# A change to a kernel

A Trainium2 kernel in raw Bass. Each change is traced through the code before it is run; then its result is given, and at the end why.

## The inputs

The reference program's inputs, by name, type and shape:

~~~text
x: float32 [16, 128, 256]
ctx_512: float32 [16, 128, 64]
L0_attn_conv_w: float32 [8192, 1, 4]
L0_attn_w_qkv: float32 [256, 8192]
L0_attn_w_z: float32 [256, 4096]
L0_attn_w_b: float32 [256, 32]
L0_attn_w_a: float32 [256, 32]
L0_attn_w_out: float32 [4096, 256]
L0_attn_dt_bias: float32 [32]
L0_attn_A_log: float32 [32]
L0_attn_norm_w: float32 [128]
L0_ffn_Wr: float32 [256, 7]
L0_ffn_br: float32 [7]
L0_ffn_gate_bias: float32 [7]
L0_ffn_Wup: float32 [7, 256, 256]
L0_ffn_bup: float32 [7, 256]
L0_ffn_Wgate: float32 [7, 256, 256]
L0_ffn_bgate: float32 [7, 256]
L0_ffn_Wdown: float32 [7, 256, 256]
L0_ffn_bdown: float32 [7, 256]
L0_ffn_Wsu: float32 [256, 256]
L0_ffn_bsu: float32 [256]
L0_ffn_Wsg: float32 [256, 256]
L0_ffn_bsg: float32 [256]
L0_ffn_Wsd: float32 [256, 256]
L0_ffn_bsd: float32 [256]
~~~

## The kernel

This version passes the check below. Parts that the changes do not touch are left out, as marked.

~~~python
import concourse.bass as bass
from concourse import mybir
from contextlib import ExitStack
# ... lines 4 to 12 stand in the diff
C_ONE, C_NW, C_M2, C_MQ, C_M1, C_PH, C_MH = 0, 1, 2, 3, 7, 9, 13
C_NK, C_R2, C_SK, C_NQ, C_SS, C_RR, C_XS = 24, 212, 144, 48, 96, 112, 128
C_DT, C_AL = 144, 176
W_KQ, W_V, W_Z = 0, 512, 1024
Q_BUP, Q_BGT, Q_WR, Q_BR, Q_GB, Q_W8, Q_MK = 0, 16, 32, 48, 56, 64, 72
Q_ST, Q_AG, Q_RS = 96, 192, 224
# ... lines 19 to 25 stand in the diff
cst xt_ps x_raw x_hi x_lo ba_ps ab pos e_ab u_ab ln_u inv_u a_exp sp gcum gcum_sb hj gt_ps gt_sb
hi_kq lo_kq hi_v lo_v hi_z lo_z wo_scaled
kq_proj kq_tap3 kq_conv kq_silu sq nq_mm nq_row nq_tr nq nk r2 rk sk kq_mm bp
dec dec_exp inv
zeros u1 u1_sb t64 t64_sb tt64 tt64_sb u2 u2_sb tt128 tt128_sb
z_mm z_silu v_proj v_tap3 v_conv v_silu v_tr vv d_mm delta o_mm og ss xs rr on on_tr on_T out_mm y_add
# ... lines 32 to 50 left out
def mixed_steps(first, ramp, last, order):
    for b in range(B + 5):
        e0 = 2 * (b - 5)
        for step in (order if b >= RAMP else last if b == RAMP - 1 else ramp if b else first).split():
            kind, i = step[0], int(step[-1]) if step[-1].isdigit() else 0
            back = 2 if kind == "Z" else kind in "SWVETXA"
# ... lines 57 to 92 left out
def decoder_layer(nc, x, ctx_kv, conv_w, w_qkv, w_z, w_b, w_a, w_out, dt_bias, a_log, norm_w,
# ... lines 94 to 101 left out
    with st:
        width = {}
        def sb(name, *dims):
            n = 1
            for d in dims:
                n *= d
            t = st.enter_context(nc.sbuf_tensor(name, [128, n], f32))
            width[name] = n
            return t
        def at(t, off, dims, p0=0, pn=128):
            w = width[t.name]
            return bass.AP(t, p0 * w + off, [[w, pn]] + [list(d) for d in dims])
# ... lines 114 to 116 left out
        def ps(i, off=0, dims=((1, 512),), p0=0, pn=128):
            return at(PS[i], off, dims, p0, pn)
        sem = {k: st.enter_context(nc.semaphore("s_" + k)) for k in SEMS}
        sem_e = [st.enter_context(nc.semaphore(f"s_ld_e{e8}")) for e8 in range(4)]
# ... lines 121 to 125 left out
        scratch = nc.dram_tensor("decay_rows", [HV, B, S], f32).ap()
        x_scr = nc.dram_tensor("x_blocks", [2, 4, 32, 32, 32], f32).ap()
# ... lines 128 to 134 stand in the diff
        WO = sb("WO", 2, 256)
        EB = sb("EB", 3, 2, 4, 128)
        A1 = sb("A1", 2, 4, 128)
        A2 = sb("A2", 2, 4, 128)
        Q2 = sb("Q2", 2, 4, 128)
        SZ = sb("SZ", 2, 4, 2, 128)
        DL = sb("DL", 8, 128)
        X = sb("X", 32, 32)
        TI = sb("TI", 32, 32)
        TM = sb("TM", 1024)
        UT = sb("UT", 256)
# ... lines 146 to 149 left out
        SM = sb("SM", 244)
        PICK = sb("PICK", 63)
        NQR = sb("NQR", 128)
        RK = sb("RK", 32)
        def sbr(name, n, dt=f32r, stack=st):
            t = stack.enter_context(nc.sbuf_tensor(name, [128, n], dt))
            width[name] = n
            return t
        with ExitStack() as first:
            BP = sbr("BP", SLOTS * 2048, f32, stack=first)
            XH, XL = sbr("XH", 4096, stack=first), sbr("XL", 4096, stack=first)
# ... lines 161 to 169 stand in the diff
        def x_part(i):
            return (i % 2) * 2048 + (i // 2) * 512
        full = [[1, 1024]]
        idn = at(IDN, 0, [[1, 128]])
        one = at(SM, C_ONE, [[1, 1]])
        pr8 = range(8)
        def q(off, dims, p0=0, pn=128):
            return at(A1, off, dims, p0, pn)
        def kq_buf(n):
            return A2 if n < 6 and n % 2 else A1
        def z_half(m, i):
            return at(SZ, (m % 2) * 1024 + i * 512, [[1, 512]])
        def slot(n, off, dims, p0=0, pn=128):
            return at(BP, (n % SLOTS) * 2048 + off, dims, p0, pn)
        def on_buf(k):
# ... lines 185 to 194 stand in the diff
            return at(X2, (g % 2) * 2048 + 1024 + off, [[1, n]])
        def u_buf(idx, off, n):
            return at((DL, A2)[idx % 2], off, [[1, n]])
        def u_hi(idx, off, n):
            return at(UW, (idx % 2) * 2048 + off, [[1, n]])
        def u_lo(idx, off, n):
            return at(UW, (idx % 2) * 2048 + 1024 + off, [[1, n]])
        def s_buf(idx, off, n):
            return at(SZ, (idx % 2) * 1024 + off, [[1, n]])
        def we(idx, part, off, n):
            return at(WE, (idx % 4) * 2048 + part * 512 + off, [[1, n]])
        def w_down(idx, off, n):
            return at(EB, 2048 + (idx % 2) * 512 + off, [[1, n]])
        with nc.Block() as block:
            @block.sync
            def _(sp):
# ... lines 211 to 245 left out
                def store_x(n):
# ... lines 247 to 250 left out
                    for c in range(4):
                        sp.dma_start(x_scr[j % 2, c, 8 * g:8 * g + 8].rearrange("i s t -> s i t"),
                                     slot(n, 32 * c, [[256, 8], [1, 32]], 32 * c, 32)).then_inc(sem["st_x"], 16)
                def load_x(j):
                    sp.wait_ge(sem["st_x"], 256 * (j + 1))
                    if j:
                        sp.wait_ge(sem["inv"], INV_OPS * j)
                    sp.dma_start(at(X, 0, full), x_scr[j % 2].rearrange("c i s t -> (c i) (s t)")).then_inc(sem["ld_xb"], 16)
                def store_t(j):
                    sp.wait_ge(sem["inv"], INV_OPS * (j + 1))
                    if j >= 2:
                        sp.wait_ge(sem["ld_tt"], 256 * (j - 1))
                    sp.dma_start(tt_scr[j % 2].rearrange("c i s t -> (c i) (s t)"), at(TI, 0, full)).then_inc(sem["st_t"], 16)
                    sp.wait_ge(sem["tn"], j + 1)
                    if j >= 2:
                        sp.wait_ge(sem["ld_ta"], 192 * (j - 1))
                    sp.dma_start(tn_scr[j % 2].rearrange("c i s t -> (c i) (s t)"), at(TM, 0, full)).then_inc(sem["st_tn"], 16)
                def load_ta(m):
                    j, g = divmod(m, 4)
# ... lines 270 to 276 stand in the diff
                def load_tt(m):
# ... lines 278 to 289 stand in the diff
                    if n >= 3:
                        sp.wait_ge(sem["bp"], 4 * (n - 3) + 4)
# ... lines 292 to 295 left out
                                     ).then_inc(ld_rows[n % 3], 16)
                def load_raw(e8):
# ... lines 298 to 306 stand in the diff
                    sp.dma_start(hl_scr[e8], halves(e8, 0, 2048)).then_inc(st_hl[e8 % 2], 16)
                load_kq(0)
# ... lines 309 to 320 left out
                sp.wait_ge(st_rows[1], 128)
                load_rows(2)
# ... lines 323 to 329 stand in the diff
                        load_x(n // 4 - 1)
                    if 0 <= m < NSTEP and m % 4 == 1 and m // 4 + 1 < HK:
                        load_z(m // 4 + 1)
                    if n % 4 == 1 and n // 4 + 1 < HK:
# ... lines 334 to 349 stand in the diff
                        store_halves(e8)
                        if e8 + 2 < 8:
                            load_raw(e8 + 2)
                    if m == NSTEP - 4:
                        sp.wait_ge(sem["st_t"], 16 * HK)
                        sp.wait_ge(sem["st_tn"], 16 * HK)
                        sp.wait_ge(sem["kq_mm"], 2 * NSTEP)
# ... lines 357 to 369 left out
                sp.wait_ge(sem["o_mm"], 2 * NSTEP)
                for j in range(2):
                    sp.wait_ge(st_hl[j], 64)
                for idx in range(32):
                    e8 = idx % 8
# ... lines 375 to 380 left out
                    sp.dma_start(at(WE, (idx % 4) * 2048, [[1, 2048]]).bitcast(f32), hl_scr[e8]).then_inc(sem_e[idx % 4], 16)
                    if idx >= 2:
                        sp.wait_ge(sem["down"], 2 * (idx - 2) + 2)
                    sp.dma_start(w_down(idx, 0, 512).rearrange("p (k n) -> p k n", k=2),
                                 (wsd if e8 == 7 else wdown[e8]).rearrange("(k p) n -> p k n", p=128)).then_inc(ld_down[idx % 2], 16)
# ... lines 386 to 390 left out
            def _(pool):
# ... lines 392 to 396 left out
                def split_lo(name, off, j):
                    pool.wait_ge(sem["hi_" + name], j + 1)
                    pool.tensor_tensor(at(WL, off, [[1, 512]]), at(WR, off, [[1, 512]]), at(WH, off, [[1, 512]]).bitcast(f32),
                                       ALU.subtract).then_inc(sem["lo_" + name], 1)
# ... lines 401 to 423 left out
                def block_keys(b):
                    pool.wait_ge(sem["x1_T"], 2 * b + 2)
                    if b >= 2:
                        pool.wait_ge(sem["score"], max(N_SCORE[b - 2, i] for i in pr8))
                    elif b == 0:
                        pool.wait_ge(sem["d_mm"], 2 * NSTEP)
# ... lines 430 to 447 left out
                def split_raw_lo(e8):
                    for part in range(2):
                        pool.wait_ge(sem["raw_hi"], 2 * e8 + part + 1)
                        pool.tensor_tensor(halves(e8, part * 1024 + 512, 512).bitcast(f32r), raw(e8, part * 512, 512),
                                           halves(e8, part * 1024, 512), ALU.subtract).then_inc(sem["raw_lo"], 1)
                split_lo("kq", W_KQ, 0)
                decay(0)
                for n in range(NT):
                    m, k = n - LAG3, n - LAG4
                    vn = m + 1
                    s1, s3, sv = n < NSTEP, 0 <= m < NSTEP, 0 <= vn < NSTEP
                    if n % 4 == 3 and EARLY <= n and n + 1 < NSTEP:
                        split_lo("kq", W_KQ, n // 4 + 1)
                    for e8 in SPLITS.get(n, ()):
                        split_raw_lo(e8)
                    if sv and vn % 4 == 3 and vn + 1 < NSTEP:
                        split_lo("v", W_V, vn // 4 + 1)
                    if s3 and m % 4 == 3 and m + 1 < NSTEP:
# ... lines 466 to 473 stand in the diff
                        if n:
                            pool.wait_ge(sem["nq_mm"], n)
                        pool.tensor_tensor(at(Q2, 0, full), at(buf, 0, full), at(buf, 0, full), ALU.mult).then_inc(sem["sq"], 1)
                    if 0 < k < NSTEP and k % 4 == 0:
                        scale_wo(k // 4)
                    if EARLY - 1 <= n and n + 2 < NSTEP:
                        decay(n + 2)
                    if n == 5:
                        split_lo("v", W_V, 0)
                        split_lo("z", W_Z, 0)
# ... lines 484 to 509 left out
                    if m == NSTEP - 2:
# ... lines 511 to 513 left out
                        pool.wait_ge(sem["kq_mm"], 2 * NSTEP)
# ... lines 515 to 528 left out
                for kind, a, i in POOL_STEPS:
# ... lines 530 to 533 left out
                    elif kind == "r0":
                        for kt in range(2):
# ... lines 536 to 538 left out
                            elif a:
                                pool.wait_ge(sem["o_mm"], 2 * NSTEP)
# ... lines 541 to 558 left out
            def _(act):
                def split_hi(name, off, j):
                    act.wait_ge(sem["ld_" + name], (32 if name == "kq" else 16) * (j + 1))
                    if j and name == "kq":
                        act.wait_ge(sem["kq_proj"], 8 * j)
                    if j and name == "v":
                        act.wait_ge(sem["v_proj"], 8 * j)
                    if j and name == "z":
                        act.wait_ge(sem["z_mm"], 8 * j)
                    act.activation(at(WH, off, [[1, 512]]), at(WR, off, [[1, 512]]), ACT.Copy).then_inc(sem["hi_" + name], 1)
                def kq_tap3(n):
                    back = n - 2 if n < 6 else n - 1
                    if back >= 0:
                        act.wait_ge(sem["kq_mm"], 2 * back + 2)
                        act.wait_ge(sem["sq"], back + 1)
                    if n == 0:
                        act.wait_ge(sem["ld_small"], 96)
                    for i, tile in enumerate((HK + n // 4, n // 4)):
                        act.wait_ge(sem["kq_proj"], 2 * n + 1 + i)
                        act.activation(at(kq_buf(n), i * 512, [[1, 512]]), ps(i), ACT.Copy,
                                       scale=at(CW, tile * 4 + 3, [[1, 1]])).then_inc(sem["kq_tap3"], 1)
                def decay_exp(n):
                    act.wait_ge(sem["dec"], 2 * n + 2)
                    act.activation(at(EB, (n % 3) * 1024, full), at(EB, (n % 3) * 1024, full), ACT.Exp).then_inc(sem["dec_exp"], 1)
                def v_tap3(n, i):
                    if n:
                        act.wait_ge(sem["v_tr"], 2 * n)
                    act.wait_ge(sem["v_proj"], 2 * n + 1 + i)
                    act.activation(at(A2, i * 512, [[1, 512]]), ps(i), ACT.Copy,
                                   scale=at(CW, (32 + 2 * (n // 4) + i) * 4 + 3, [[1, 1]])).then_inc(sem["v_tap3"], 1)
                def on_T(k, i):
                    act.wait_ge(sem["on_tr"], 2 * k + 1 + i)
                    act.wait_ge(sem["o_mm"], 2 * k + 2)
                    act.activation(at(on_buf(k), i * 512, [[1, 512]]), ps(4 + i), ACT.Copy).then_inc(sem["on_T"], 1)
                def z_silu(m, i):
                    if i == 0 and m >= 2:
                        act.wait_ge(sem["on_tr"], 2 * (m - 2) + 2)
# ... lines 596 to 605 left out
                def x1_T(b):
                    act.wait_ge(sem["x1_tr"], b + 1)
                    if b >= 2:
                        act.wait_ge(sem["score"], max(N_SCORE[b - 2, i] for i in pr8))
                    if b == 0:
                        act.wait_ge(sem["inv"], INV_OPS * HK)
                    act.activation(at(X, (b % 2) * 256, [[1, 256]]), ps(t_bank(b), 0, [[1, 256]]), ACT.Copy,
# ... lines 613 to 615 left out
                    act.activation(at(X, 512 + (b % 2) * 256, [[1, 256]]), ps(t_bank(b), 256, [[1, 256]]), ACT.Copy).then_inc(sem["x1_T"], 1)
                def split_raw_hi(e8):
                    act.wait_ge(ld_raw[e8 % 2], 32 * (e8 // 2 + 1))
# ... lines 619 to 630 stand in the diff
                    act.activation(at(XH, x_part(i), [[1, 512]]), at(BP, x_part(i), [[1, 512]]), ACT.Copy).then_inc(sem["x_hi"], 1)
                    if i == 3:
                        split_hi("kq", W_KQ, 0)
# ... lines 634 to 644 left out
                for h in range(2):
                    act.wait_ge(sem["ln_u"], h + 1)
# ... lines 647 to 658 stand in the diff
                    if s3 and m:
                        squares(m - 1, 1)
# ... lines 661 to 673 stand in the diff
                        z_silu(m, 0)
                    if s3:
# ... lines 676 to 689 stand in the diff
                        v_tap3(vn, 1)
                    if n == 5:
                        split_hi("v", W_V, 0)
# ... lines 693 to 702 stand in the diff
                        split_hi("z", W_Z, m // 4 + 1)
                    for e8 in SPLITS.get(n, ()):
                        split_raw_hi(e8)
                    if n == 0:
                        decay_exp(0)
                    if n < EARLY:
# ... lines 709 to 726 stand in the diff
                    if s3:
                        if s4:
                            act.wait_ge(sem["out_mm"], 2 * k + 2 if m < NSTEP - 1 else 2 * k)
                        for i in range(2):
                            act.wait_ge(sem["d_mm"], 2 * m + 1 + i)
                            act.activation(at(DL, i * 512, [[1, 512]]), ps(4 + i), ACT.Copy).then_inc(sem["delta"], 1)
                    if EARLY <= n and n + 1 < NSTEP:
                        kq_tap3(n + 1)
                    if sv:
                        act.wait_ge(sem["sk"], vn // 4 + 1)
                        if m >= 0:
                            act.wait_ge(sem["d_mm"], 2 * m + 2)
                        for b in range(4):
                            act.wait_ge(sem["v_tr"], 2 * vn + 1 + b // 2)
                            act.activation(at(VV, b * 256, [[1, 256]]), ps(4 + b // 2, (b % 2) * 256, [[1, 256]]), ACT.Copy,
                                           scale=at(SM, C_SK + (vn % 8) * 4 + b, [[1, 1]])).then_inc(sem["vv"], 1)
                    if s3:
                        act.wait_ge(sem["o_mm"], 2 * m + 2)
                        squares(m, 0)
                    if m == NSTEP - 1:
# ... lines 747 to 753 stand in the diff
                for kind, a, i in ACT_STEPS:
# ... lines 755 to 765 left out
                    elif kind == "w" and i % 2:
# ... lines 767 to 769 left out
                        act.activation(at(WT, i * 512, [[1, 512]]), ps(w_bank(a, i)), ACT.Copy).then_inc(sem["wt_act"], 1)
                    elif kind == "n":
                        x1_T(a)
                    elif kind == "r0":
                        for kt in range(2):
# ... lines 775 to 778 left out
                            act.activation(at(Q2, kt * 512, [[1, 512]]), ps(2 + kt), ACT.Copy).then_inc(sem["x2_T"], 1)
                            if a >= 2:
                                act.wait_ge(sem["up"], 16 * (a - 1))
                            act.activation(x2_hi(a, kt * 512, 512), ps(2 + kt), ACT.Copy).then_inc(sem["x2_hi"], 1)
# ... lines 783 to 785 left out
                    elif kind == "r3":
# ... lines 787 to 789 left out
                        act.activation(at(U2, 0, [[1, 512]], 0, 8), ps(2, 0, [[1, 512]], 0, 8), ACT.Copy).then_inc(sem["p_T"], 1)
# ... lines 791 to 806 left out
            def _(dve):
# ... lines 808 to 820 left out
                inv = sem["inv"]
                def inverse(j):
# ... lines 823 to 826 left out
                    dve.tensor_copy(at(TI, 0, [[33, 32]]), at(RK, 0, [[1, 32]])).then_inc(inv, 1)
                    dve.scalar_tensor_tensor(at(TI, 1, [[66, 16]]), at(X, 1, [[66, 16]]), -1.0, at(RK, 0, [[2, 16]]), ALU.mult,
                                             ALU.mult).then_inc(inv, 1)
                    done = INV_OPS * j + 2
                    yield 200
                    dve.wait_ge(inv, done)
                    dve.tensor_tensor(at(TI, 1, [[66, 16]]), at(TI, 1, [[66, 16]]), at(RK, 1, [[2, 16]]), ALU.mult).then_inc(inv, 1)
# ... lines 834 to 837 left out
                    for s in (2, 4, 8):
                        nb, blk = 16 // s, 66 * s
                        mid = ([s * s, nb * s], [1, s], [s, s])
                        for it in range(min(nb, s)):
                            if nb <= s:
                                o, xo, to = it * s ** 3, it * blk + s, it * blk
                                dims = ([[s * s, s], [s, s], [1, s]], [[0, s], [32, s], [1, s]], [[32, s], [1, s], [0, s]])
                            else:
                                o, xo, to = it * s * s, s, it * 32
                                dims = ([[s ** 3, nb], [s, s], [1, s]], [[blk, nb], [32, s], [1, s]], [[blk, nb], [1, s], [0, s]])
# ... lines 848 to 852 left out
                        dve.tensor_reduce(at(UT, 0, [[1, nb * s * s]]), at(TM, 0, mid), AX.X, ALU.add,
                                          negate=False).then_inc(inv, 1)
                        done += 1
                        yield 100 + nb * s * s * s
                        for it in range(min(nb, s)):
                            if nb <= s:
                                o, xo, to = it * s ** 3, it * blk + s * 33, it * s * s
                                dims = ([[s * s, s], [s, s], [1, s]], [[0, s], [32, s], [1, s]], [[s, s], [1, s], [0, s]])
                            else:
                                o, xo, to = it * s * s, s * 33, it * s
                                dims = ([[s ** 3, nb], [s, s], [1, s]], [[blk, nb], [32, s], [1, s]], [[s * s, nb], [1, s], [0, s]])
                            dve.wait_ge(inv, done)
                            dve.tensor_tensor(at(TM, o, dims[0]), at(TI, xo, dims[1]), at(UT, to, dims[2]), ALU.mult).then_inc(inv, 1)
                            done += 1
                            yield 100 + nb * s * s * s // min(nb, s)
                        dve.wait_ge(inv, done)
                        dve.tensor_reduce(at(TI, s, [[blk, nb], [32, s], [1, s]]), at(TM, 0, mid),
                                          AX.X, ALU.add, negate=True).then_inc(inv, 1)
                        done += 1
                        yield 100 + nb * s * s * s
                    for q4 in range(4):
                        k0, kn = 4 * q4, 16 - 4 * q4
                        dve.wait_ge(inv, done)
                        dve.tensor_tensor(at(TM, 0, [[16 * kn, 4], [16, kn], [1, 16]]), at(X, k0 * 32 + 16, [[0, 4], [32, kn], [1, 16]]),
                                          at(TI, k0 * 32 + k0, [[32, 4], [1, kn], [0, 16]]), ALU.mult).then_inc(inv, 1)
                        done += 1
                        yield 100 + 64 * kn
                        dve.wait_ge(inv, done)
                        dve.tensor_reduce(at(UT, k0, [[1, 4], [16, 16]]), at(TM, 0, [[16 * kn, 4], [1, 16], [16, kn]]), AX.X,
                                          ALU.add).then_inc(inv, 1)
                        done += 1
                        yield 100 + 64 * kn
                    for q4 in range(4):
                        i0, kn = 4 * q4, 4 * q4 + 4
                        dve.wait_ge(inv, done)
                        dve.tensor_tensor(at(TM, 0, [[16 * kn, 4], [16, kn], [1, 16]]),
                                          at(TI, 16 * 32 + 16 + i0, [[1, 4], [32, kn], [0, 16]]),
                                          at(UT, 0, [[0, 4], [16, kn], [1, 16]]), ALU.mult).then_inc(inv, 1)
                        done += 1
                        yield 100 + 64 * kn
                        dve.wait_ge(inv, done)
                        dve.tensor_reduce(at(TI, 16 + i0, [[1, 4], [32, 16]]), at(TM, 0, [[16 * kn, 4], [1, 16], [16, kn]]), AX.X,
                                          ALU.add, negate=True).then_inc(inv, 1)
# ... lines 896 to 907 left out
                def norm_x1(g):
                    dve.wait_ge(sem["y_add"], 2 * (NSTEP - 4 + g) + 2)
                    if g == 0:
                        dve.wait_ge(sem["kq_mm"], 2 * NSTEP)
# ... lines 912 to 932 left out
                def norm_apply(b, aggr, rs, done, power):
# ... lines 934 to 940 stand in the diff
                    dve.wait_ge(sem["xt_ps"], i + 1)
                    dve.tensor_copy(at(BP, x_part(i), [[1, 512]]), ps(x_part(i) // 512)).then_inc(sem["x_raw"], 1)
                def x_low(i):
                    dve.wait_ge(sem["x_hi"], i + 1)
                    dve.tensor_tensor(at(XL, x_part(i), [[1, 512]]), at(BP, x_part(i), [[1, 512]]),
# ... lines 946 to 962 left out
                spl = sem["sp"]
# ... lines 964 to 993 left out
                def products(n, h):
                    dve.wait_ge(sem["dec_exp"], n + 1)
                    if n >= SLOTS:
                        dve.wait_ge(sem["o_mm"], 2 * (n - SLOTS) + 2)
                    dve.wait_ge(sem["kq_mm"], 2 * n + 1 + h)
# ... lines 999 to 1009 left out
                def gate(m, i):
                    dve.wait_ge(sem["z_silu"], 2 * m + 1 + i)
                    dve.wait_ge(sem["o_mm"], 2 * m + 1 + i)
# ... lines 1013 to 1037 left out
                for n in range(NT):
                    m, k = n - LAG3, n - LAG4
                    vn = m + 1
                    s1, s3, s4, sv = n < NSTEP, 0 <= m < NSTEP, 0 <= k < NSTEP, 0 <= vn < NSTEP
# ... lines 1042 to 1112 left out
                for kind, a, i in DVE_STEPS:
# ... lines 1114 to 1200 left out
                    elif kind == "d":
                        g, e8 = divmod(a, 8)
# ... lines 1203 to 1221 left out
            def _(pe):
# ... lines 1223 to 1232 left out
                def kq_proj(n):
# ... lines 1234 to 1239 left out
                    vn = n - 1 - LAG3 + 1
# ... lines 1241 to 1249 left out
                    pe.wait_ge(sem["sq"], n + 1)
# ... lines 1251 to 1294 left out
                    pe.wait_ge(sem["sp"], 6 * h + 6)
# ... lines 1296 to 1312 left out
                def v_proj(n, i):
                    if n % 4 == 0 and i == 0:
                        pe.wait_ge(sem["lo_v"], n // 4 + 1)
                    if n + LAG3 - 1 < NSTEP:
                        pe.wait_ge(sem["kq_conv"], 6 * (n + LAG3 - 1) + 5 + i)
                    else:
                        pe.wait_ge(sem["v_conv"], 6 * (n - 1) + 5 + i)
                    proj(i, W_V + 128 * i, n % 4).then_inc(sem["v_proj"], 1)
                def on_tr(k, i):
                    if i == 0:
                        pe.wait_ge(sem["on"], k + 1)
                    if k + 1 < NSTEP:
                        pe.wait_ge(sem["z_silu"], 2 * (k + 1) + 1 + i)
                    else:
                        pe.wait_ge(sem["delta"], 2 * NSTEP)
                    for j in range(4):
                        t = pe.transpose(ps(4 + i, j * 128, [[1, 128]]), at(SZ, (k % 2) * 1024 + (4 * i + j) * 128, [[1, 128]]), idn)
                    t.then_inc(sem["on_tr"], 1)
                def out_proj(k, i):
# ... lines 1332 to 1334 left out
                    if k + 2 >= NSTEP:
                        pe.wait_ge(sem["og"], 2 * NSTEP - i)
# ... lines 1337 to 1343 stand in the diff
                        for v in range(2):
                            t = pe.matmul(ps(7 - i, b * 256, [[1, 256]]), at(on_buf(k), (4 * i + 2 * b + v) * 128, [[1, 128]]),
                                          at(WO, v * 256, [[1, 256]]), start=(v == 0), stop=(v == 1))
# ... lines 1347 to 1353 stand in the diff
                    if m:
                        pe.wait_ge(sem["on_T"], 2 * (m - 1) + 1 + i)
                    else:
                        pe.wait_ge(sem["z_silu"], 2 * m + 1 + i)
# ... lines 1358 to 1376 stand in the diff
                                      start=True, stop=True)
                    t.then_inc(sem["o_mm"], 1)
                decay_sums(0)
                for n in range(NT):
                    m, k = n - LAG3, n - LAG4
                    vn = m + 1
# ... lines 1383 to 1396 stand in the diff
                        kq_proj(n + 1)
                    if 1 <= n <= NSTEP:
# ... lines 1399 to 1435 stand in the diff
                        for b in range(4):
# ... lines 1437 to 1442 left out
                            t = pe.matmul(ps(2 + b // 2, (b % 2) * 256, [[1, 256]]), at(buf, b * 128, [[1, 128]]),
# ... lines 1444 to 1466 stand in the diff
                        out_proj(k, 1)
# ... lines 1468 to 1471 left out
                    if n >= EARLY:
                        kq_proj(n + 1)
                    if sv:
                        pe.wait_ge(sem["v_silu"], vn + 1)
# ... lines 1476 to 1495 left out
                for kind, a, i in PE_STEPS:
# ... lines 1497 to 1572 left out
                    elif kind == "u":
                        g, e8 = divmod(a, 8)
# ... lines 1575 to 1605 left out
def kernel(**inputs):
    import numpy as _np
# ... lines 1608 to 1614 stand in the diff
        arrays[f"in_{name}_dram"] = a
# ... lines 1616 to 1620 left out
~~~

## The check

Each version is built for the chip and then run in the instruction-level simulator with its race detector on. The run must end, and the outputs must be finite and agree with the reference within bounds. A version can fail by a data race, a semaphore race, a deadlock, NaN or inf, wrong values, a read of memory that it has not written, or a refusal by the build. The simulator fills memory that was never written with NaN and refuses most reads of bytes that still belong to an earlier tile.

## Change 1, to the kernel above

~~~diff
--- before.py
+++ after.py
@@ -4,9 +4,9 @@
 B, S, H = 16, 128, 256
 HV, HK = 32, 16
 NSTEP = 4 * HK
-LAG3, LAG4 = 8, 9
-EARLY = 7
-SLOTS = 9
+LAG3, LAG4 = 9, 10
+EARLY = 8
+SLOTS = 10
 RING = 12
 NT = NSTEP + LAG4
 NEG = -1.0e30
@@ -19,7 +19,7 @@
 Q_MX, Q_RC, Q_XO = 256, 288, 320
 Q_G, Q_BG, Q_F1, Q_F2, Q_T, Q_S, Q_P = 576, 608, 640, 672, 704, 736, 768
 Q_ST2, Q_AG2, Q_RS2 = 832, 844, 848
-SPLITS = {NSTEP + 3: (0,), NSTEP + 4: (1, 2), NSTEP + 5: (3, 4), NSTEP + 6: (5, 6), NSTEP + 7: (7,)}
+SPLITS = {NSTEP + 4: (0,), NSTEP + 5: (1, 2), NSTEP + 6: (3, 4), NSTEP + 7: (5, 6), NSTEP + 8: (7,)}
 INV_OPS = 41
 SEMS = """ld_x ld_small ld_kq ld_v ld_z ld_wo ld_rows0 ld_rows1 ld_rows2 ld_ctx ld_c st_rows0 st_rows1 st_out
 ld_d0 ld_d1 ld_raw0 ld_raw1 raw_hi raw_lo st_hl0 st_hl1 st_x ld_xb st_t st_tn ld_tt ld_ta tn
@@ -128,7 +128,7 @@
         tt_scr = nc.dram_tensor("tt_blocks", [2, 4, 32, 32, 32], f32).ap()
         tn_scr = nc.dram_tensor("tn_blocks", [2, 4, 32, 32, 32], f32).ap()
         Y = sb("Y", B, H)
-        TTF = sb("TTF", 8, 128)
+        TTF = sb("TTF", 2, 8, 128)
         TA = sb("TA", 8, 64)
         U1 = sb("U1", 8, 32)
         U2 = sb("U2", 8, 64)
@@ -161,9 +161,8 @@
             WH, WL = sbr("WH", 1536, stack=first), sbr("WL", 1536, stack=first)
             WR = sbr("WR", 1536, f32, stack=first)
             VV = sbr("VV", 1024, f32, stack=first)
-        X2 = sbr("X2", 4096)
+        X2, UW, WE = sbr("X2", 4096), sbr("UW", 4096), sbr("WE", 8192)
         CX = sb("CX", 4096)
-        WE, UW = sbr("WE", 8192), sbr("UW", 4096)
         KB = sb("KB", 16, 128)
         SC = sb("SC", 32, 128)
         WT = sb("WT", 32, 128)
@@ -185,10 +184,12 @@
             return A2 if k == NSTEP - 2 else DL
         def y_row(b):
             return at(Y, b * 256, [[1, 256]])
+        def tt(u, off, dims, p0=0, pn=128):
+            return at(TTF, (u % 2) * 1024 + off, dims, p0, pn)
         def raw(e8, off=0, n=1024):
-            return at(BP, 2048 + 1024 * (e8 % 2) + off, [[1, n]])
+            return at(BP, 2048 * 4 + 1024 * (e8 % 2) + off, [[1, n]])
         def halves(e8, off, n):
-            return at(BP, 2048 * (4 + e8 % 2) + off, [[1, n]])
+            return at(BP, 2048 * (5 + e8 % 2) + off, [[1, n]])
         def x2_hi(g, off, n):
             return at(X2, (g % 2) * 2048 + off, [[1, n]])
         def x2_lo(g, off, n):
@@ -270,7 +271,7 @@
                     if g == 0:
                         sp.wait_ge(sem["st_tn"], 16 * (j + 1))
                     if m:
-                        sp.wait_ge(sem["u2"], 2 * m)
+                        sp.wait_ge(sem["u2"], m)
                     for c, off in enumerate((0, 32, 0)):
                         sp.dma_start(at(TA, off, [[64, 8], [1, 32]], 32 * c, 32),
                                      tn_scr[j % 2, c, 8 * g:8 * g + 8].rearrange("i s t -> s i t")).then_inc(sem["ld_ta"], 16)
@@ -278,12 +279,12 @@
                     j, g = divmod(m, 4)
                     if g == 0:
                         sp.wait_ge(sem["st_t"], 16 * (j + 1))
-                    if m:
-                        sp.wait_ge(sem["d_mm"], 2 * m)
+                    if m >= 2:
+                        sp.wait_ge(sem["d_mm"], 2 * (m - 2) + 2)
                     else:
                         sp.wait_ge(sem["zeros"], 1)
                     for c in range(4):
-                        sp.dma_start(at(TTF, 32 * c, [[128, 8], [1, 32]], 32 * c, 32),
+                        sp.dma_start(tt(m, 32 * c, [[128, 8], [1, 32]], 32 * c, 32),
                                      tt_scr[j % 2, c, 8 * g:8 * g + 8].rearrange("i s t -> s i t")).then_inc(sem["ld_tt"], 16)
                 def load_rows(n):
                     hk, g = divmod(n, 4)
@@ -298,9 +299,9 @@
                     if e8 >= 2:
                         sp.wait_ge(sem["raw_lo"], 2 * (e8 - 2) + 2)
                     else:
-                        sp.wait_ge(sem["o_mm"], 2 * (NSTEP - 9) + 2)
+                        sp.wait_ge(sem["o_mm"], 2 * (NSTEP - 10) + 2)
                     for part, w in enumerate((wsu, wsg) if e8 == 7 else (wup[e8], wgate[e8])):
-                        sp.dma_start(at(BP, 2048 + 1024 * (e8 % 2) + part * 512, [[256, 2], [1, 256]]),
+                        sp.dma_start(at(BP, 2048 * 4 + 1024 * (e8 % 2) + part * 512, [[256, 2], [1, 256]]),
                                      w.rearrange("(k p) n -> p k n", p=128)).then_inc(ld_raw[e8 % 2], 16)
                 def store_halves(e8):
                     sp.wait_ge(sem["raw_lo"], 2 * e8 + 2)
@@ -323,7 +324,7 @@
                 load_wo(0)
                 for n in range(NT):
                     m, k = n - LAG3, n - LAG4
-                    vn = m + 1
+                    vn, wn = m + 1, m + 2
                     if 0 < k < NSTEP and k % 4 == 0:
                         load_wo(k // 4)
                     if n % 4 == 0 and 4 <= n <= NSTEP:
@@ -334,16 +335,16 @@
                         load_kq(n // 4 + 1)
                     if 0 <= vn < NSTEP and vn % 4 == 1 and vn // 4 + 1 < HK:
                         load_v(vn // 4 + 1)
-                    if 0 <= vn < NSTEP and vn % 4 == 0:
-                        store_t(vn // 4)
-                    if 0 <= vn < NSTEP:
-                        load_ta(vn)
-                        load_tt(vn)
+                    if 0 <= wn < NSTEP and wn % 4 == 0:
+                        store_t(wn // 4)
+                    if 0 <= wn < NSTEP:
+                        load_ta(wn)
+                        load_tt(wn)
                     if n < NSTEP:
                         store_x(n)
                     if n + 3 < NSTEP:
                         load_rows(n + 3)
-                    if n == NSTEP + 1:
+                    if n == NSTEP + 2:
                         load_raw(0)
                         load_raw(1)
                     for e8 in SPLITS.get(n, ()):
@@ -466,8 +467,8 @@
                         split_lo("z", W_Z, m // 4 + 1)
                     if n < EARLY:
                         decay(n + 1)
-                        if n == 2:
-                            split_lo("kq", W_KQ, 1)
+                        if n in (2, 6):
+                            split_lo("kq", W_KQ, n // 4 + 1)
                     if s1:
                         buf = kq_buf(n)
                         pool.wait_ge(sem["kq_silu"], n + 1)
@@ -619,12 +620,14 @@
                     if e8 >= 2:
                         act.wait_ge(st_hl[e8 % 2], 16 * (e8 // 2))
                     else:
-                        act.wait_ge(sem["o_mm"], 2 * (NSTEP - 6 + e8) + 2)
+                        act.wait_ge(sem["o_mm"], 2 * (NSTEP - 9 + e8) + 2)
                     for part in range(2):
                         act.activation(halves(e8, part * 1024, 512).bitcast(f32r), raw(e8, part * 512, 512), ACT.Copy).then_inc(sem["raw_hi"], 1)
-                def u2_copy(m, i):
-                    act.wait_ge(sem["u2"], 2 * m + 1 + i)
-                    act.activation(at(U2, i * 256, [[1, 256]], 64, 64), ps(7, i * 256, [[1, 256]], 64, 64), ACT.Copy,
+                def u2_copy(n):
+                    act.wait_ge(sem["u2"], n + 1)
+                    if n:
+                        act.wait_ge(sem["tt128"], n)
+                    act.activation(at(U2, 0, [[1, 512]], 64, 64), ps(7, 0, [[1, 512]], 64, 64), ACT.Copy,
                                    scale=-1.0).then_inc(sem["u2_sb"], 1)
                 for i in range(8):
                     act.wait_ge(sem["x_raw"], i + 1)
@@ -647,12 +650,12 @@
                     act.activation(at(DL, h * 512, [[1, 512]]), at(X, h * 512, [[1, 512]]), ACT.Exp, scale=-1.0).then_inc(sem["inv_u"], 1)
                 for n in range(NT):
                     m, k = n - LAG3, n - LAG4
-                    vn = m + 1
+                    vn, wn = m + 1, m + 2
                     s1, s3, s4, sv = n < NSTEP, 0 <= m < NSTEP, 0 <= k < NSTEP, 0 <= vn < NSTEP
                     if n % 4 == 3 and EARLY <= n and n + 1 < NSTEP:
                         split_hi("kq", W_KQ, n // 4 + 1)
-                    if s3:
-                        act.wait_ge(sem["u1"], m + 1)
+                    if sv:
+                        act.wait_ge(sem["u1"], vn + 1)
                         for i in range(2):
                             act.activation(at(U1, 0, [[1, 256]], 32 + 64 * i, 32), ps(6 + i, 0, [[1, 256]], 32 + 64 * i, 32), ACT.Copy,
                                            scale=-1.0).then_inc(sem["u1_sb"], 1)
@@ -661,13 +664,13 @@
                     if s1:
                         act.wait_ge(sem["kq_conv"], 6 * n + 6)
                         act.activation(at(kq_buf(n), 0, full), at(kq_buf(n), 0, full), ACT.Silu).then_inc(sem["kq_silu"], 1)
-                    if s3:
-                        act.wait_ge(sem["tt64"], m + 1)
+                    if sv:
+                        act.wait_ge(sem["tt64"], vn + 1)
                         for i in range(2):
-                            act.activation(at(TTF, 32 + 64 * i, [[128, 8], [1, 32]], 64 * i, 32),
+                            act.activation(tt(vn, 32 + 64 * i, [[128, 8], [1, 32]], 64 * i, 32),
                                            ps(6 + i, 0, [[32, 8], [1, 32]], 64 * i, 32), ACT.Copy).then_inc(sem["tt64_sb"], 1)
-                    if s3:
-                        act.wait_ge(sem["t64"], m + 1)
+                    if sv:
+                        act.wait_ge(sem["t64"], vn + 1)
                         act.activation(at(TA, 0, [[64, 8], [1, 32]], 32, 32), ps(6, 256, [[1, 256]], 32, 32),
                                        ACT.Copy).then_inc(sem["t64_sb"], 1)
                     if s3:
@@ -676,14 +679,12 @@
                         z_silu(m, 1)
                     if s1 and sv and vn % 4 == 3:
                         split_hi("v", W_V, vn // 4 + 1)
-                    if s3 and not s1:
-                        u2_copy(m, 0)
                     if sv:
                         v_tap3(vn, 0)
                     if n < EARLY:
                         kq_tap3(n + 1)
-                        if n == 2:
-                            split_hi("kq", W_KQ, 1)
+                        if n in (2, 6):
+                            split_hi("kq", W_KQ, n // 4 + 1)
                     if s1 and s3 and m % 4 == 3:
                         split_hi("z", W_Z, m // 4 + 1)
                     if sv:
@@ -693,10 +694,12 @@
                         split_hi("z", W_Z, 0)
                     if m == NSTEP - 1:
                         x1_T(0)
-                    if s3 and s1:
-                        u2_copy(m, 0)
+                    if sv:
+                        u2_copy(vn)
                     if s3:
-                        u2_copy(m, 1)
+                        act.wait_ge(sem["tt128"], m + 1)
+                        act.activation(tt(m, 64, [[128, 8], [1, 64]], 0, 64), ps(6, 0, [[64, 8], [1, 64]], 0, 64),
+                                       ACT.Copy).then_inc(sem["tt128_sb"], 1)
                     if not s1 and sv and vn % 4 == 3 and vn + 1 < NSTEP:
                         split_hi("v", W_V, vn // 4 + 1)
                     if not s1 and s3 and m % 4 == 3 and m + 1 < NSTEP:
@@ -709,18 +712,15 @@
                         decay_exp(n + 1)
                     if s4 and k < NSTEP - 1:
                         on_T(k, 0)
-                    if sv and vn % 4 == 0:
-                        act.wait_ge(sem["inv"], INV_OPS * (vn // 4 + 1))
+                    if 0 <= wn < NSTEP and wn % 4 == 0:
+                        act.wait_ge(sem["inv"], INV_OPS * (wn // 4 + 1))
                         act.activation(at(TM, 0, [[1, 32], [32, 32]]), at(TI, 0, [[32, 32], [1, 32]]), ACT.Copy).then_inc(sem["tn"], 1)
                     if s4 and k < NSTEP - 1:
                         on_T(k, 1)
-                    if s3:
-                        act.wait_ge(sem["tt128"], m + 1)
-                        act.activation(at(TTF, 64, [[128, 8], [1, 64]], 0, 64), ps(6, 0, [[64, 8], [1, 64]], 0, 64),
-                                       ACT.Copy).then_inc(sem["tt128_sb"], 1)
-                    if EARLY <= n and n % 2 and n + 1 < NSTEP:
+                    if EARLY <= n and n % 2 == 0 and n + 1 < NSTEP:
                         decay_exp(n + 1)
-                        decay_exp(n + 2)
+                        if n + 2 < NSTEP:
+                            decay_exp(n + 2)
                     if sv:
                         act.wait_ge(sem["v_conv"], 6 * vn + 6)
                         act.activation(at(A2, 0, full), at(A2, 0, full), ACT.Silu).then_inc(sem["v_silu"], 1)
@@ -747,7 +747,7 @@
                         squares(m, 1)
                     if m in (NSTEP - 3, NSTEP - 2):
                         act.wait_ge(sem["ld_ctx"], 16)
-                        act.wait_ge(sem["o_mm"], 2 * (NSTEP - 7) + 2)
+                        act.wait_ge(sem["o_mm"], 2 * (NSTEP - 5) + 2)
                         for g in range(2 * (m - NSTEP + 3), 2 * (m - NSTEP + 3) + 2):
                             act.activation(at(CX, 8 * g, [[32, 128], [1, 8]]), at(TI, 0, [[8, 128], [1, 8]]),
                                            ACT.Copy).then_inc(sem["ctx_rep"], 1)
@@ -934,7 +934,7 @@
                     dve.wait_ge(power, b + 1)
                     dve.tensor_scalar(y_row(b), y_row(b), q(aggr, [[1, 1]]), q(rs, [[1, 1]]), ALU.subtract,
                                       ALU.mult).then_inc(done, 1)
-                dve.memset(at(TTF, 0, full), 0.0)
+                dve.memset(at(TTF, 0, [[1, 2048]]), 0.0)
                 dve.memset(at(TA, 0, [[1, 512]]), 0.0).then_inc(sem["zeros"], 1)
                 dve.memset(at(TI, 0, full), 0.0).then_inc(sem["zeros"], 1)
                 for i in range(8):
@@ -1337,7 +1337,7 @@
                         if k + 1 == NSTEP:
                             pe.wait_ge(sem["y_add"], 2 * (k - 1) + 1 + i)
                     elif i == 0:
-                        pe.wait_ge(sem["u2_sb"], 2 * (k + 1) + 2)
+                        pe.wait_ge(sem["u2_sb"], k + 3)
                     else:
                         pe.wait_ge(sem["tt128_sb"], k + 2)
                     for b in range(2):
@@ -1347,7 +1347,10 @@
                     t.then_inc(sem["out_mm"], 1)
                 def tt128(m, pr):
                     return pe.matmul(ps(6, pr * 64, [[1, 64]], 0, 64), at(U2, pr * 64, [[1, 64]], 64, 64),
-                                     at(TTF, pr * 128 + 64, [[1, 64]], 64, 64), start=True, stop=True)
+                                     tt(m, pr * 128 + 64, [[1, 64]], 64, 64), start=True, stop=True)
+                def u2(n, pr):
+                    return pe.matmul(ps(7, pr * 64, [[1, 64]], 64, 64), slot(n, pr * 256 + 64, [[1, 64]], 0, 64),
+                                     at(TA, pr * 64, [[1, 64]], 0, 64), start=True, stop=True)
                 def deltas(m, i):
                     if i == 0:
                         pe.wait_ge(sem["tt128_sb"], m + 1)
@@ -1358,19 +1361,17 @@
                     pe.wait_ge(sem["vv"], 4 * m + 2 + 2 * i)
                     for j in range(4):
                         pr = 4 * i + j
-                        t = pe.matmul(ps(4 + i, j * 128, [[1, 128]]), at(TTF, pr * 128, [[1, 128]]), at(VV, pr * 128, [[1, 128]]),
+                        t = pe.matmul(ps(4 + i, j * 128, [[1, 128]]), tt(m, pr * 128, [[1, 128]]), at(VV, pr * 128, [[1, 128]]),
                                       start=True, stop=True)
                     t.then_inc(sem["d_mm"], 1)
                 def outputs(m, i):
                     pe.wait_ge(sem["delta"], 2 * m + 1 + i)
-                    if m == NSTEP - 1 and i:
-                        pe.wait_ge(sem["u2_sb"], 2 * m + 2)
-                    elif m == NSTEP - 1:
+                    if m == NSTEP - 1 and i == 0:
                         pe.wait_ge(sem["tt128_sb"], m + 1)
-                    elif m:
+                    elif 0 < m < NSTEP - 1:
                         pe.wait_ge(sem["y_add"], 2 * (m - 1) + 2 - i)
-                    elif i:
-                        pe.wait_ge(sem["u2_sb"], m + 1)
+                    elif m == 0 and i:
+                        pe.wait_ge(sem["u2_sb"], m + 2)
                     for j in range(4):
                         pr = 4 * i + j
                         t = pe.matmul(ps(6 + i, j * 128, [[1, 128]]), slot(m, pr * 256 + 128, [[1, 128]]), at(DL, pr * 128, [[1, 128]]),
@@ -1383,14 +1384,14 @@
                     s1, s3, s4, sv = n < NSTEP, 0 <= m < NSTEP, 0 <= k < NSTEP, 0 <= vn < NSTEP
                     if s3:
                         z_proj(m, 0)
-                    if s3:
-                        pe.wait_ge(sem["ld_ta"], 48 * (m + 1))
-                        if m:
+                    if sv:
+                        pe.wait_ge(sem["ld_ta"], 48 * (vn + 1))
+                        if m >= 1:
                             pe.wait_ge(sem["og"], 2 * m)
                         for pr in pr8:
                             for i in range(2):
                                 r0 = 64 * i
-                                t = pe.matmul(ps(6 + i, pr * 32, [[1, 32]], r0 + 32, 32), slot(m, pr * 256 + r0 + 32, [[1, 32]], r0, 32),
+                                t = pe.matmul(ps(6 + i, pr * 32, [[1, 32]], r0 + 32, 32), slot(vn, pr * 256 + r0 + 32, [[1, 32]], r0, 32),
                                               at(TA, pr * 64, [[1, 32]], r0, 32), start=True, stop=True)
                         t.then_inc(sem["u1"], 1)
                     if n < EARLY:
@@ -1399,37 +1400,44 @@
                         norms(n - 1)
                     if s3:
                         z_proj(m, 1)
-                    if s3:
-                        pe.wait_ge(sem["ld_tt"], 64 * (m + 1))
-                        pe.wait_ge(sem["u1_sb"], 2 * m + 2)
+                    if sv:
+                        pe.wait_ge(sem["ld_tt"], 64 * (vn + 1))
+                        pe.wait_ge(sem["u1_sb"], 2 * vn + 2)
                         for pr in pr8:
-                            t = pe.matmul(ps(6, 256 + pr * 32, [[1, 32]], 32, 32), at(TTF, pr * 128 + 32, [[1, 32]], 32, 32),
+                            t = pe.matmul(ps(6, 256 + pr * 32, [[1, 32]], 32, 32), tt(vn, pr * 128 + 32, [[1, 32]], 32, 32),
                                           at(U1, pr * 32, [[1, 32]], 32, 32), start=True, stop=True)
                         t.then_inc(sem["t64"], 1)
-                    if s3:
                         for pr in pr8:
                             for i in range(2):
                                 r0 = 32 + 64 * i
                                 t = pe.matmul(ps(6 + i, pr * 32, [[1, 32]], 64 * i, 32), at(U1, pr * 32, [[1, 32]], r0, 32),
-                                              at(TTF, pr * 128 + r0, [[1, 32]], r0, 32), start=True, stop=True)
+                                              tt(vn, pr * 128 + r0, [[1, 32]], r0, 32), start=True, stop=True)
                         t.then_inc(sem["tt64"], 1)
-                    if sv:
                         v_proj(vn, 0)
                     if n % 4 == 0 and 4 <= n <= NSTEP:
                         norms_tr(n // 4 - 1)
-                    if sv and s1:
+                    if sv:
                         v_proj(vn, 1)
                     if m == NSTEP - 1:
                         x1_tr(0)
+                    if sv:
+                        pe.wait_ge(sem["t64_sb"], vn + 1)
+                        pe.wait_ge(sem["tt64_sb"], 2 * vn + 2)
                     if s3:
-                        pe.wait_ge(sem["t64_sb"], m + 1)
-                        pe.wait_ge(sem["tt64_sb"], 2 * m + 2)
-                        for pr in range(4):
-                            t = pe.matmul(ps(7, pr * 64, [[1, 64]], 64, 64), slot(m, pr * 256 + 64, [[1, 64]], 0, 64),
-                                          at(TA, pr * 64, [[1, 64]], 0, 64), start=True, stop=True)
-                        t.then_inc(sem["u2"], 1)
-                    if sv and not s1:
-                        v_proj(vn, 1)
+                        pe.wait_ge(sem["u2_sb"], m + 1)
+                    for pr in pr8:
+                        if s3:
+                            t = tt128(m, pr)
+                            if pr == 7:
+                                t.then_inc(sem["tt128"], 1)
+                        if sv:
+                            t = u2(vn, pr)
+                            if pr == 7:
+                                t.then_inc(sem["u2"], 1)
+                    if s4 and k < NSTEP - 1:
+                        on_tr(k, 0)
+                    if s4 and k < NSTEP - 1:
+                        on_tr(k, 1)
                     if s1:
                         buf = kq_buf(n)
                         pe.wait_ge(sem["kq_silu"], n + 1)
@@ -1444,23 +1452,6 @@
                                           at(buf, b * 128, [[512, 2], [1, 128]]), start=True, stop=True)
                             if b % 2:
                                 t.then_inc(sem["kq_mm"], 1)
-                    if s3:
-                        pe.wait_ge(sem["u2_sb"], 2 * m + 1)
-                        for pr in range(4):
-                            t = pe.matmul(ps(7, (4 + pr) * 64, [[1, 64]], 64, 64), slot(m, (4 + pr) * 256 + 64, [[1, 64]], 0, 64),
-                                          at(TA, (4 + pr) * 64, [[1, 64]], 0, 64), start=True, stop=True)
-                            if pr == 3:
-                                t.then_inc(sem["u2"], 1)
-                            tt128(m, pr)
-                    if s4 and k < NSTEP - 1:
-                        on_tr(k, 0)
-                    if s4 and k < NSTEP - 1:
-                        on_tr(k, 1)
-                    if s3:
-                        pe.wait_ge(sem["u2_sb"], 2 * m + 2)
-                        for pr in range(4, 8):
-                            t = tt128(m, pr)
-                        t.then_inc(sem["tt128"], 1)
                     if s4 and k < NSTEP - 2:
                         out_proj(k, 0)
                     if s4 and k < NSTEP - 2:
@@ -1608,7 +1599,7 @@
     import concourse.bacc as _bacc
     from concourse import mybir as _mybir
     from concourse.bass_utils import run_bass_kernel_spmd as _run
-    nc = _bacc.Bacc("TRN2", target_bir_lowering=False, num_devices=1)
+    nc = _bacc.Bacc("TRN2", target_bir_lowering=False, num_devices=1, dynamic_dma_scratch_size=1024)
     arrays, args = {}, []
     for name in _INS:
         a = _np.ascontiguousarray(inputs[name])
~~~

### Trace

1. Hunks, in order.
- LAG3, LAG4, EARLY and SLOTS go to 9, 10, 8, 10. SPLITS moves one trip later.
- TTF doubles. UW and WE are allocated before CX. `tt(u, ...)` picks a half of TTF. `raw` moves to ring slot 4, `halves` to slots 5 and 6.
- SP: `load_ta` waits `u2 >= m`, `load_tt` waits d_mm of m-2, and stores and loads run on `wn = m + 2`.
- Pool and ACT: kq splits at n of 2 and 6; one `u2_copy` per step; u1, tt64 and t64 copies move to `vn`; the tt128 copy moves earlier; decay_exp pairs run on even n; the CX guard changes.
- DVE: the memset covers 2048 elements.
- PE: u1, t64, tt64 and u2 run for vn, with tt128(m) interleaved; on_tr precedes kq_mm; the waits of out_proj and outputs change.
- Builder: `dynamic_dma_scratch_size=1024`.

2. Space. BP grows from 73728 to 81920 bytes and TTF from 4096 to 8192, so 12288 bytes per partition in all. The `first` group becomes 81920+32768+18432+4096 = 137216 bytes, against 122880 for its overlay. Some allocations are left out, so no total can be formed. The scratch is cut to 1024, which by the skill page on SBUF (a 16 KiB descriptor carveout) would release about 15 KiB. The visible DMAs are issued from SP, which that carveout does not serve.

3. Does the overlay hit live slots? With 8 KiB slots, X2 covers slots 0-1, UW 2-3, WE 4-7, CX 8-9.
- Slots 8 and 9 last hold n=58 and 59. The guard `2 * (NSTEP - 5) + 2` names 59, so CX is safe.
- raw in slot 4 last held n=54 = NSTEP-10, the value waited on.
- halves in slots 5 and 6 last held 55 and 56, matched by `NSTEP - 9 + e8`.
- WE is loaded after `o_mm` 128 and both st_hl, so the raw work is over.
- KB, SC and WT lie on XH, XL, WH and part of WL. Their last readers are projections, ahead of d_mm(63) on PE, and block_keys(0) waits d_mm 128.

4. Ring reuse. products(n) waits `o_mm` of n-10. With m = n-9 that is m-1, the previous trip. Trip n=10 waits outputs(0), issued at n=9. No cycle.

5. TTF halves. load_tt(0) and load_tt(1) take the `zeros` branch, and `zeros` rises after the 2048-element memset. load_tt(2) waits d_mm 2, the last reader of half 0. All new readers and ACT copies into TTF use the parity of their own step: t64, tt64 and tt64_sb use vn; tt128, its copy and deltas use m. A middle trip m=20 loads wn=22 after deltas(20). Closed.

6. TA and U2. load_ta(m) waits u2 count m, the last u2(m-1) matmul, and PE had waited t64_sb before it. `u2_copy(n)` waits tt128 count n, so tt128(n-1) has read U2. PE waits `u2_sb >= m + 1` before tt128(m). At m=0: tt128(0) and u2(1) issue, then u2_copy(1) waits tt128 1. No cycle.

7. Inverse timing. store_t(j) at wn=4j is n=4j+7; formerly vn=4j with LAG3=8 was also n=4j+7. The ACT `tn` copy falls on that same trip.

8. kq splits and decay. kq_proj(4) runs at n=3 after the split at 2; kq_proj(8) at n=7 after the split at 6, which waits kq_proj 16, reached by kq_proj(7) at n=6. decay at n=7 makes 8 and then 9. decay_exp makes 9 and 10 at n=8, and 63 alone at n=62. Each is covered once, and EB's three buffers see the same distances.

9. Banks 6 and 7 in the steady state. u1(vn) waits og 2m, so outputs(m-1) were consumed. t64_sb and tt64_sb are waited before tt128 and u2. The interleaved pair uses bank 6 and bank 7, so the different row tiles do not share a bank. out_proj(k,0) on bank 7 waits u2_sb k+3 = m+2, which is u2_copy(vn). out_proj(k,1) on bank 6 waits tt128_sb. outputs waits y_add in matching crossed order.

10. First trip. u2(0) fills bank 7 at n=8; u1(1) rewrites part of it at n=9 with no og wait. Can it overtake u2_copy(0)? PE waits `v_silu` 1 at the end of n=8. That ACT instruction follows u2_copy(0), and the skill page on PSUM calls the ScalarE queue strict FIFO with updates fired on completion. FIFO alone does not state completion order. However, the sems that u2_copy and v_silu raise count one engine's work in order, and counts such as `u2_sb` already depend on that. This closes on that footing, not on a direct wait.

11. Last trip. At m=63, sv is false, so the og wait vanishes with u1, yet tt128(63) writes bank 6, where outputs(62,0) was read by gate(62,0). `u2_sb >= 64` comes from trip 62 and says nothing of the gate. PE still runs z_proj(63) and x1_tr(0) before it. x1_tr(0) needs the normalised row from DVE, which follows gate(62) if norm_x1(0) stands late in trip 62. The DVE loop is left out, so this is open. Bank 7 closes: on_tr(62) waits `on` 63 before outputs(63,1).

12. on_tr before kq_mm. PE now waits on(k) before kq_mm(n). A cycle would need on(k) behind products(n) on DVE or behind something waiting on kq_mm(n). The unchanged order of those lines is left out; printed Pool lines before that point wait kq_silu(n) and not kq_mm(n). Not shown to fail.

13. ACT against PE at a middle trip. ACT order is u1_sb, kq_silu, tt64_sb, t64_sb, z_silu, v_tap3, u2_copy, tt128_sb, on_T. PE order is u1, t64, tt64, v_proj, u2 with tt128, on_tr, kq_mm. Each wait points backward or across without crossing.

14. Weighing. No certain fault appears in the printed lines. The riskiest new access is tt128(63) into bank 6 without the og wait; x1_tr(0) ahead of it is the likely closing line. A PSUM race there ranks first among possible failures, then a cycle at on_tr. Slot arithmetic, parity and counts all agree, so a pass is the forecast, with moderate confidence.

Verdict before the run: it passes the check (chance of passing: 62 in 100).

### Result

The version deadlocked.

~~~text
DeadlockException: Deadlock detected!
simulate(): machine quiescent with 12 timeline(s) still parked — deadlock:
  Core 0: ACT waits for PL, PL waits for ACT.
  Core 0: ACT is stuck at I-3604 (EventSemaphore, just before kernel.py:579): s_sq (Sem159) is 6 and must be >= 7. PL I-1847 (TensorTensor, kernel.py:477) would add 1, but comes 2 instructions after I-1844, where PL is stuck; 57 more instructions would add to it.
  Core 0: PL is stuck at I-1844 (TensorTensor, kernel.py:400): s_hi_kq (Sem148) is 2 and must be >= 3. ACT I-3610 (Activation, kernel.py:569) would add 1, but comes 4 instructions after I-3604, where ACT is stuck; 13 more instructions would add to it.
  Core 0: DVE is stuck at I-9974 (TensorScalarPtr, kernel.py:815): s_kq_tap3 (Sem156) is 14 and must be >= 15. ACT I-3605 (Activation, kernel.py:579) would add 1, but comes 1 instruction after I-3604, where ACT is stuck; 113 more 
~~~

## Trying a fix

ACT is parked in `kq_tap3(7)`, called in trip 6: `back` is `n - 1` = 6, so it needs `sq` 7, the square of n=6. Pool would raise that in the same trip, but is parked ahead of it in `split_lo("kq", W_KQ, 2)`, which needs `hi_kq` 3. ACT raises that in `split_hi("kq", W_KQ, 2)`, placed after `kq_tap3(7)`. The change to `n in (2, 6)` set this off. At n=2, `kq_tap3(3)` has `back` = 1 and needs only `sq` 2, from trip 1. DVE's wait for `kq_tap3` 15 is downstream; its entry is cut. A repair must let Pool square n=6 before waiting for `hi_kq`. Moving Pool's split adds no wait to ACT's path. The v and z splits at n=5 already follow the square.

~~~diff
--- before.py
+++ after.py
@@ -468,6 +468,4 @@
                     if n < EARLY:
                         decay(n + 1)
-                        if n in (2, 6):
-                            split_lo("kq", W_KQ, n // 4 + 1)
                     if s1:
                         buf = kq_buf(n)
@@ -476,4 +474,6 @@
                             pool.wait_ge(sem["nq_mm"], n)
                         pool.tensor_tensor(at(Q2, 0, full), at(buf, 0, full), at(buf, 0, full), ALU.mult).then_inc(sem["sq"], 1)
+                        if n in (2, 6):
+                            split_lo("kq", W_KQ, n // 4 + 1)
                     if 0 < k < NSTEP and k % 4 == 0:
                         scale_wo(k // 4)
~~~

`sq` 7 now needs only `kq_silu` 7 and `nq_mm` 6, both reachable before `kq_tap3(7)`. ACT then raises `hi_kq` 3, and Pool's split still precedes `kq_proj(8)` of trip 7. Counts and space are unchanged. The risk lies in what the early deadlock hid: bank 7 between `u2_copy(0)` and `u1(1)`, bank 6 at `tt128(63)`, and `on_tr` ahead of the `kq_mm` matmuls. Left-out waits make those the main doubt. Chance of passing: 66 in 100.

The patched version passed the check.

The pass confirms that the cycle is gone in the simulator; the patched version was not run on a chip. The patch cures the fault. Pool gives up splitting ahead of the square in trips 2 and 6. The move at n=2 was not needed and was not tested alone. "Needs only" is too strong: `decay(7)` also precedes the square in Pool's queue. Placing `kq_proj(8)` after the split rests on left-out waits. "A repair must let Pool square n=6 before waiting for `hi_kq`" is also too strong: by the printed waits, moving ACT's `split_hi` ahead of `kq_tap3(7)` would break this cycle too. That was not run, and the waits inside `kq_proj` and `load_kq` are left out.

## Why change 1 failed

The deciding rule is that each engine issues in order, so two engines deadlock when each holds, ahead of the increment the other needs, a wait for the other's own later increment. It follows from the code's waits and the message. Before the change `EARLY` was 7, so the split for j=2 stood at the head of trip 7 on both engines, above that trip's `kq_tap3(8)` and square. A chip would hang too: the Trainium skill's page on debugging hangs lists unsatisfiable semaphore waits as a cause (not run).

The trace in hindsight. Step 8 visited the fault and closed too soon. It said "kq_proj(8) at n=7 after the split at 6, which waits kq_proj 16", and weighed PE's count alone. It did not place the split among its neighbours in trip 6: ACT has `kq_tap3(n + 1)` above it, and Pool has the `sq` multiply below it. Step 14's "No certain fault appears in the printed lines" was therefore false.

Step 13 ordered the engines for a middle trip only, where the `n < EARLY` branch does not run, so its clean result says nothing of the early trips.

Steps 11 and 12 left two suspicions open, the bank 6 write and the earlier `on_tr`. The patched version keeps both unchanged and passed; that clears them in the simulator only. The sums in steps 2 and 3 hold on recount.

To carry over. When a change adds or moves a wait, above all in a branch that only some trips run, write out the instruction order of every engine concerned for each such trip and evaluate each wait's count there, including conditionals such as `n < 6` that the change left at their old bound.
